# A change to a kernel

A Trainium2 kernel in raw Bass. Each change is traced through the code before it is run; then its result is given, and at the end why.

## The inputs

From the reference program:

~~~python
kernel_name = 'mk_decoder_postln_d2_seqx_r8_69ee01'
~~~

The reference program's inputs, by name, type and shape:

~~~text
x: float32 [32, 128, 128]
ctx_1024: float32 [32, 128, 128]
L0_attn_ln1_g: float32 [128]
L0_attn_ln1_b: float32 [128]
L0_attn_Wqkv: float32 [128, 384]
L0_attn_bqkv: float32 [384]
L0_attn_Wo: float32 [128, 128]
L0_attn_bo: float32 [128]
L0_attn_ln2_g: float32 [128]
L0_attn_ln2_b: float32 [128]
L0_attn_W1: float32 [128, 512]
L0_attn_b1: float32 [512]
L0_attn_W2: float32 [512, 128]
L0_attn_b2: float32 [128]
L0_xattn_W_Q: float32 [16, 128, 8]
L0_xattn_W_K: float32 [16, 128, 8]
L0_xattn_W_V: float32 [16, 128, 8]
L0_xattn_g_w: float32 [128, 128]
L0_xattn_g_b: float32 [128]
L0_xattn_out_w: float32 [128, 128]
L0_xattn_out_b: float32 [128]
L0_ffn_norm1_w: float32 [128]
L0_ffn_norm2_w: float32 [128]
L0_ffn_wq: float32 [128, 128]
L0_ffn_wk: float32 [128, 128]
L0_ffn_wv: float32 [128, 128]
L0_ffn_wo: float32 [128, 128]
L0_ffn_router_w: float32 [128, 8]
L0_ffn_sh_gate: float32 [128, 256]
L0_ffn_sh_up: float32 [128, 256]
L0_ffn_sh_down: float32 [256, 128]
L0_ffn_e_gate: float32 [8, 128, 256]
L0_ffn_e_up: float32 [8, 128, 256]
L0_ffn_e_down: float32 [8, 256, 128]
L1_attn_inW_f: float32 [512, 128]
L1_attn_convW_f: float32 [256, 1, 4]
L1_attn_convB_f: float32 [256]
L1_attn_xpW_f: float32 [40, 256]
L1_attn_dtW_f: float32 [256, 8]
L1_attn_dtB_f: float32 [256]
L1_attn_Alog_f: float32 [256, 16]
L1_attn_Dp_f: float32 [256]
L1_attn_outW_f: float32 [128, 256]
L1_attn_inW_b: float32 [512, 128]
L1_attn_convW_b: float32 [256, 1, 4]
L1_attn_convB_b: float32 [256]
L1_attn_xpW_b: float32 [40, 256]
L1_attn_dtW_b: float32 [256, 8]
L1_attn_dtB_b: float32 [256]
L1_attn_Alog_b: float32 [256, 16]
L1_attn_Dp_b: float32 [256]
L1_attn_outW_b: float32 [128, 256]
L1_xattn_W_Q: float32 [128, 128]
L1_xattn_W_K: float32 [128, 128]
L1_xattn_W_V: float32 [128, 128]
L1_xattn_W_O: float32 [128, 128]
L1_ffn_w_gate: float32 [384, 128]
L1_ffn_w_up: float32 [384, 128]
L1_ffn_w_down: float32 [128, 384]
~~~

## The kernel

This version passes the check below. Parts that the changes do not touch are left out, as marked.

~~~python
from contextlib import ExitStack
import numpy as np
import concourse.bass as bass
from concourse import mybir
ALU = mybir.AluOpType
ACT = mybir.ActivationFunctionType
F32 = mybir.dt.float32
BF16 = mybir.dt.bfloat16
U32 = mybir.dt.uint32
AX_X = mybir.AxisListType.X
B, T, D = 32, 128, 128
G = 4
NG = B // G
GT = G * T
BANK = 512
H, HD = 16, D // 16
QUAD = 32
NJ = T // QUAD
NK = H // NJ
# ... lines 20 to 30 left out
    def sb(self, name, shape, dt=F32):
        return self.stack.enter_context(self.nc.sbuf_tensor(f"{self.stage}_{name}", shape, dt))
    def ps(self, name, shape, dt=F32):
        return self.stack.enter_context(self.nc.psum_tensor(f"{self.stage}_{name}", shape, dt))
    def sem(self, name):
        semaphore = self.nc.alloc_semaphore(f"{self.stage}_{name}")
        COUNTED.append(semaphore)
        return semaphore
class Steps:
    def __init__(self, engine, sem, base=0, per_loop=0):
        self.engine, self.sem, self.base, self.n, self.per_loop = engine, sem, base, 0, per_loop
    def then(self, instruction):
        instruction.then_inc(self.sem, 1)
        self.n += 1
    def settle(self):
        self.engine.wait_ge(self.sem, self.base + self.n)
    def settle_apart(self, passed):
        self.settle()
        self.engine.sem_inc(passed, 1)
    def closed(self):
        assert self.n == self.per_loop, f"the loop's body has {self.n} steps"
# ... lines 52 to 54 left out
    steps.then(nc.vector.scalar_tensor_tensor(out=left, in0=out, scalar=-(q + 1.0), in1=largest, op0=ALU.mult, op1=ALU.add))
# ... lines 56 to 58 left out
    steps.then(nc.vector.scalar_tensor_tensor(out=out, in0=left, scalar=1.0 / q, in1=out, op0=ALU.mult, op1=ALU.add))
# ... lines 60 to 68 left out
def bn(ap, *dims):
    return bass.AP(ap.tensor, ap.offset, [ap.ap[0]] + [list(d) for d in dims])
def spread(ap, n):
    return bass.AP(ap.tensor, ap.offset, list(ap.ap) + [[0, n]])
def repeat(ap, n):
    return bass.AP(ap.tensor, ap.offset, [ap.ap[0], [0, n]] + list(ap.ap[1:]))
# ... lines 75 to 100 left out
    def root(self, nc, pool, c, n):
        pool.wait_ge(self.var_ready, n + 1)
        nc.gpsimd.tensor_tensor(self.rstd[:], self.var[:], c.minus_half[:], ALU.pow).then_inc(self.rstd_ready, 1)
    def apply(self, nc, dve, x, out, n, done):
        dve.wait_ge(self.rstd_ready, n + 1)
        for b in range(G):
            r = self.rstd[:, b:b + 1]
            if self.rms:
                nc.vector.tensor_scalar(out(b), x[:, b, :], r, None, ALU.mult).then_inc(done, 1)
            else:
                nc.vector.tensor_scalar(out(b), x[:, b, :], self.moments[:, b, 0:1], r, ALU.subtract, ALU.mult).then_inc(done, 1)
class Parts:
    SLOTS = 8
    ROWS = 7 * HD
    STEPS = 4
    HALF = 64
# ... lines 117 to 123 left out
        self.qT = m.sb("qT", [T, 2, H // 2, T], BF16)
        self.kT = m.sb("kT", [T, 2, H // 2, T], BF16)
# ... lines 126 to 162 left out
def all_steps(engine, before, step, after=2):
# ... lines 164 to 170 left out
def attention(nc, stage, x_all, y_all, c, p, rope):
    PAIRS, HALF, NS, SLOTS, RING = H // 2, 64, 3, 6, 3
    with ExitStack() as stack:
        m = Mem(nc, stack, stage)
        NP = 4 if rope else 2
        w_qk = m.sb("w_qk", [D, NP, D])
        w_v = m.sb("w_v", [D, D])
        w_o = m.sb("w_o", [D, D])
        gain = m.sb("gain", [D, 2])
        before = Norm(m, "before", rms=not rope)
# ... lines 181 to 187 left out
        v_wide = m.sb("v_wide", [T, 2, G, H, QUAD])
        top = m.sb("top", [T, 2, 2, PAIRS])
# ... lines 190 to 195 left out
        inv = m.sb("inv", [T, H])
        att = m.sb("att", [T, 2 * G, D])
        attT = m.sb("attT", [D, GT])
# ... lines 199 to 208 left out
        ps_s = m.ps("ps_s", [T, 2, NJ, T])
        ps_e = m.ps("ps_e", [T, 2, NJ, T])
        ps_o = m.ps("ps_o", [128, BANK])
        ps_u = m.ps("ps_u", [T, BANK])
        ps_r = m.ps("ps_r", [128, 2, BANK])
        loaded = m.sem("loaded")
# ... lines 215 to 217 left out
        filled = [m.sem(f"filled{bank}") for bank in range(2)]
        taken = [m.sem(f"taken{bank}") for bank in range(2)]
# ... lines 220 to 237 left out
        inv_ready = m.sem("inv_ready")
        att_ready = m.sem("att_ready")
        y_done = m.sem("y_done")
        dve_steps = m.sem("dve_steps")
        block = stack.enter_context(nc.Block())
        LAG_E, LAG_V, LAG_U, LAG_O, LEAD = 4, 5, 6, 2, 2
        FIRST, LAST = -LEAD * G, B + 2 * G
# ... lines 245 to 316 left out
        ALL_LOADED = 16 * p["n_loads"]
        @block.tensor
        def _(pe):
            def fill(key, emit):
                bank, n = AT[key]
                if n > 0:
                    pe.wait_ge(taken[bank], n)
                emit(ps_r[:, bank, :]).then_inc(filled[bank], 1)
            def turn_x(n):
                pe.wait_ge(xn_ready, (n + 1) * G)
                def emit(dst):
                    for b in range(G):
                        last = nc.tensor.transpose(dst[:, b * T:(b + 1) * T], xn[:, b, :], c.ident[:])
                    return last
                fill(("x", n), emit)
            def project(name, n, which):
                if which == 0:
                    bank, at = AT[("x", n)]
                    pe.wait_ge(taken[bank], at + 1)
                    if n == 0:
                        pe.wait_ge(loaded, ALL_LOADED)
                fill((name, n), lambda dst: nc.tensor.matmul(dst, w_qk[:, which, :], xnT[:, n % RING, :], start=True, stop=True))
            def values_in(n):
                def emit(dst):
                    for b in range(G):
                        last = nc.tensor.matmul(dst[:, b * D:(b + 1) * D], xnT[:, n % RING, b * T:(b + 1) * T], w_v[:], start=(b == 0), stop=(b == G - 1), skip_group_check=True)
                    return last
                fill(("v", n), emit)
# ... lines 345 to 382 left out
            def values(b):
# ... lines 384 to 409 left out
            def turn_att(n):
                pe.wait_ge(att_ready, (n + 1) * G)
                def emit(dst):
                    for b in range(G):
                        last = nc.tensor.transpose(dst[:, b * T:(b + 1) * T], att[:, n % 2 * G + b, :], c.ident[:])
                    return last
                fill(("a", n), emit)
            def output(n):
                bank, at = AT[("a", n)]
                pe.wait_ge(taken[bank], at + 1)
                def emit(dst):
                    for b in range(G):
                        last = nc.tensor.matmul(dst[:, b * D:(b + 1) * D], attT[:, b * T:(b + 1) * T], w_o[:], start=(b == 0), stop=(b == G - 1), skip_group_check=True)
                    return last
                fill(("o", n), emit)
# ... lines 425 to 590 left out
        def _(dve):
# ... lines 592 to 638 left out
            def add_x(n):
                bank, at = AT[("o", n)]
                dve.wait_ge(filled[bank], at + 1)
                rows = slice(n * G, (n + 1) * G)
                nc.vector.tensor_tensor(y_all[:, rows, :], ps_r[:, bank, :].rearrange("p (g d) -> p g d", g=G), x_all[:, rows, :], ALU.add).then_inc(taken[bank], 1)
# ... lines 644 to 674 left out
U = 2
def gelu_ffn(nc, stage, x_all, y_all, c, p):
    F = 4 * D
    KF = F // 128
    with ExitStack() as stack:
# ... lines 680 to 685 left out
        before = [Norm(m, f"before{u}") for u in range(U)]
        after = [Norm(m, f"after{u}") for u in range(U)]
# ... lines 688 to 691 left out
        total = m.sb("total", [T, U, G, D])
        ps_a = m.ps("ps_a", [D, U, GT])
        ps_h = m.ps("ps_h", [128, 4, GT])
        ps_y = m.ps("ps_y", [T, U, G, D])
        loaded = m.sem("loaded")
# ... lines 697 to 703 left out
        total_ready = m.sem("total_ready")
        x_ready = m.sem("x_ready")
        dve_steps = m.sem("dve_steps")
        pool_steps = m.sem("pool_steps")
        block = stack.enter_context(nc.Block())
        ALL_LOADED = 16 * 6
# ... lines 710 to 721 left out
        def _(pe):
            pe.wait_ge(loaded, ALL_LOADED)
            def turn(i):
                for u in range(U):
                    for b in range(G):
                        pe.wait_ge(yn_ready, (i * U + u) * G + b + 1)
                        last = nc.tensor.transpose(ps_a[:, u, b * T:(b + 1) * T], yn[:, u, b, :], c.ident[:])
                    last.then_inc(yn_turned, 1)
# ... lines 730 to 750 left out
        def _(act):
            act.wait_ge(loaded, ALL_LOADED)
            def copy_turned(i):
                for u in range(U):
                    act.wait_ge(yn_turned, i * U + u + 1)
                    nc.scalar.activation(ynT[:, u, :], ps_a[:, u, :], ACT.Identity, bias=gain[:, 1:2], scale=gain[:, 0:1]).then_inc(ynT_ready, 1)
# ... lines 757 to 785 left out
        def _(dve):
# ... lines 787 to 807 left out
            HALF = 2 * U * G
# ... lines 809 to 814 left out
def retention(nc, stage, x_all, ctx_dram, c, p):
    with ExitStack() as stack:
# ... lines 817 to 819 left out
        w_o = m.sb("w_o", [D, D])
# ... lines 821 to 825 left out
        xg = m.sb("xg", [T, G, D])
        ctx = m.sb("ctx", [T, G, D])
# ... lines 828 to 831 left out
        v_wide = m.sb("v_wide", [T, G, H, D])
# ... lines 833 to 843 left out
        after = Norm(m, "after")
        ps_s = m.ps("ps_s", [T, NJ, NK, T])
        ps_t = m.ps("ps_t", [T, 2, BANK])
        ps_a = m.ps("ps_a", [T, BANK])
        ps_o = m.ps("ps_o", [T, 3, D])
        loaded = m.sem("loaded")
        arrived = [m.sem(f"arrived{b}") for b in range(G)]
        padded = m.sem("padded")
# ... lines 852 to 860 left out
        scores_ready = m.sem("scores_ready")
# ... lines 862 to 871 left out
        x_ready = m.sem("x_ready")
        dve_steps = m.sem("dve_steps")
        pool_steps = m.sem("pool_steps")
        block = stack.enter_context(nc.Block())
        LOADS = ((w_qg[:, 0:D], p["w_q"]), (w_qg[:, D:2 * D], p["w_g"]), (w_kv[:, 0:D], p["w_k"]), (w_kv[:, D:2 * D], p["w_v"]),
                 (w_o[:], p["w_o"]), (b_g[:], all_rows(p["b_g"])), (b_o[:], all_rows(p["b_o"])),
                 (cos[:], p["cos"]), (sin[:], p["sin"]), (decay[:], p["decay"]))
        ALL_LOADED = 16 * len(LOADS)
# ... lines 880 to 899 left out
        def _(pe):
            pe.wait_ge(loaded, ALL_LOADED)
            def scores(i, b):
                pe.wait_ge(turn_taken, (i * G + b) * 2 + 2)
                if exists(i, b - 1):
                    pe.wait_ge(sim_ready, (i * G + b) * NJ)
                for two in range(NJ // 2):
                    for k in range(NK):
                        for j in (2 * two, 2 * two + 1):
                            r = slice(j % 2 * parts.HALF, j % 2 * parts.HALF + parts.ROWS)
                            pair = 2 * k + two
                            last = nc.tensor.matmul(ps_s[:, j, k, :], parts.kT[r, b % 2, pair, :], parts.qT[r, b % 2, pair, :],
                                                    start=(k == 0), stop=(k == NK - 1), skip_group_check=True)
                            if k == NK - 1:
                                last.then_inc(scores_ready, 1)
# ... lines 915 to 923 left out
            def values(i, b):
                for j in range(NJ):
                    pe.wait_ge(sim_ready, (i * G + b) * NJ + j + 1)
                    for k in range(NK):
                        h = head_at(j, k)
                        r = slice(k * QUAD, (k + 1) * QUAD)
                        last = nc.tensor.matmul(ps_o[r, 0, :], v_wide[:, b % G, h, r], sim[:, b % 2, j, k, :],
                                                start=(j == 0), stop=(j == NJ - 1), skip_group_check=True)
                last.then_inc(pv_ready, 1)
# ... lines 933 to 1018 left out
        def _(dve):
# ... lines 1020 to 1095 left out
            peeled, per_loop = steps.n, p["dve_steps"]
# ... lines 1097 to 1107 left out
def moe(nc, stage, x_all, y_all, c, p):
    E, F = 8, 256
    KF = F // 128
    ORDER = [E] + list(range(E))
    with ExitStack() as stack:
# ... lines 1113 to 1119 left out
        before = Norm(m, "before", rms=True)
        after = Norm(m, "after")
# ... lines 1122 to 1128 left out
        shifted = m.sb("shifted", [T, G, E])
# ... lines 1130 to 1134 left out
        at = m.sb("at", [T, G, 2])
# ... lines 1136 to 1149 left out
        loaded = m.sem("loaded")
# ... lines 1151 to 1165 left out
        exp_ready = m.sem("exp_ready")
# ... lines 1167 to 1169 left out
        x_ready = m.sem("x_ready")
        dve_steps = m.sem("dve_steps")
        passed = m.sem("passed")
        block = stack.enter_context(nc.Block())
        LOADS = ((w_gate[:, 0:E, :], p["e_gate"].rearrange("e d f -> d e f")), (w_gate[:, E, :], p["sh_gate"]),
# ... lines 1175 to 1178 left out
        ALL_LOADED = 16 * len(LOADS)
# ... lines 1180 to 1191 left out
        def _(pe):
            pe.wait_ge(loaded, ALL_LOADED)
            def turn(n):
                for b in range(G):
                    pe.wait_ge(yn_ready, n * G + b + 1)
                    last = nc.tensor.transpose(ps_a[:, b * T:(b + 1) * T], yn[:, b, :], c.ident[:])
                last.then_inc(yn_turned, 1)
# ... lines 1199 to 1238 left out
        def _(act):
            act.wait_ge(loaded, ALL_LOADED)
            def copy_turned(n, after_group):
                act.wait_ge(yn_turned, n + 1)
                if after_group is not None:
                    act.wait_ge(up_ready, (after_group + 1) * (NE * KF))
                nc.scalar.activation(ynT[:], ps_a[:], ACT.Copy, scale=gain[:, 0:1]).then_inc(ynT_ready, 1)
# ... lines 1246 to 1267 left out
            def group(i, more):
                at_i = bass.ds(i * G, G)
                nc.gpsimd.tensor_tensor(skip[:], x_all[:, at_i, :], y_all[:, at_i, :], ALU.add).then_inc(skip_ready, 1)
                if more:
                    before.root(nc, pool, c, i + 1)
                after.root(nc, pool, c, i)
# ... lines 1274 to 1278 left out
        def _(dve):
# ... lines 1280 to 1406 left out
            HEAD, per_loop = p["steps"]
# ... lines 1408 to 1419 left out
    def __init__(self, base, bank=0):
        self.base, self.bank, self.n = base, bank, 0
# ... lines 1422 to 1424 left out
def mamba(nc, stage, x_all, c, p):
    DT, N, R, W = 2, 16, D // 16, 4
    PAD = W - 1
    TP = T + PAD
    C2 = 2
    CH = N // C2
    S = CH * DT
    SLOTS = 4
# ... lines 1433 to 1436 left out
    with ExitStack() as stack:
# ... lines 1438 to 1448 left out
        xg = m.sb("xg", [T, G, D])
        xT = m.sb("xT", [D, 2, G, TP])
# ... lines 1451 to 1472 left out
        total = m.sb("total", [T, G, D])
        after = Norm(m, "after")
        ps_b = m.ps("ps_b", [128, 2, 2, C2, G // 2, T])
        ps_y = m.ps("ps_y", [128, 2, GT])
        ps_t = m.ps("ps_t", [128, 2, BANK])
        loaded = m.sem("loaded")
        prepared = m.sem("prepared")
        a_ready = m.sem("a_ready")
        group_in = m.sem("group_in")
        filled = m.sem("filled")
        taken = m.sem("taken")
# ... lines 1484 to 1500 left out
        total_ready = m.sem("total_ready")
        x_ready = m.sem("x_ready")
        dve_steps = m.sem("dve_steps")
        block = stack.enter_context(nc.Block())
        LOADS = []
# ... lines 1506 to 1519 left out
        ALL_LOADED = 16 * len(LOADS)
        PRO = 15
        PER = 2 * 10 + 2
        PREPARED = 5 + len(LOG1P_PAIRS) + 2 * DT
        ALL_TAKEN = 2
# ... lines 1525 to 1532 left out
        def fillings_before(d, s, more=True):
# ... lines 1534 to 1587 left out
        def _(pe):
            pe.wait_ge(loaded, ALL_LOADED)
            pe.wait_ge(prepared, PREPARED)
            def fill(f, emit):
                seq, bank = f.next()
                pe.wait_ge(taken, seq + 1)
                emit(ps_t[:, bank, :]).then_inc(filled, 1)
                return seq
            def turn_x(f, n):
                pe.wait_ge(group_in, n * 16 + 16)
                def emit(dst):
                    for b in range(G):
                        last = nc.tensor.transpose(dst[:, b * T:(b + 1) * T], xg[:, b, :], c.ident[:])
                    return last
# ... lines 1602 to 1614 left out
            def bc_dt(f, d):
                def emit(dst):
                    for t in range(DT):
                        last = nc.tensor.matmul(dst[0:R + 2 * N, :], w_bc[:, d, t, :], u[:, d, t, :], start=(t == 0), stop=(t == DT - 1))
                    return last
# ... lines 1620 to 1623 left out
            def b_columns(f, d):
                def emit(dst):
                    for at in range(G):
                        for t in range(DT):
                            for odd in range(2):
                                last = nc.tensor.matmul(dst[odd * HT:(odd + 1) * HT, at * N:(at + 1) * N], half_of(u, d, t, at, odd), w_bc[:, d, t, R:R + N],
                                                        start=(t == 0), stop=(t == DT - 1), skip_group_check=True)
                    return last
                fill(f, emit)
            def turn_du(f, d, t):
                def emit(dst):
                    for at in range(G):
                        for odd in range(2):
                            last = nc.tensor.matmul(dst[odd * HT:(odd + 1) * HT, at * 128:(at + 1) * 128], half_of(du, d, t, at, odd), c.ident[:],
                                                    start=True, stop=True, skip_group_check=True)
                    return last
# ... lines 1640 to 1670 left out
            def output(f, n, part):
# ... lines 1672 to 1767 left out
        def _(act):
# ... lines 1769 to 1773 left out
            def take(f, emit):
                seq, bank = f.next()
# ... lines 1776 to 1779 left out
            def copy_x(f):
                def emit(src):
                    src = src.rearrange("p (g t) -> p g t", g=G)
                    nc.scalar.copy(xT[:, 0, :, PAD:TP], src)
                    back = bn(src[:, 0, T - 1:T], (T, G), (-1, T))
                    return nc.scalar.copy(xT[:, 1, :, PAD:TP], back)
# ... lines 1786 to 1799 left out
            def softplus(f, steps, d, t, n):
# ... lines 1801 to 1803 left out
                if t == DT - 1:
                    act.wait_ge(taken, f.base + f.n + ALL_TAKEN)
# ... lines 1806 to 1866 left out
            steps = Steps(act, act_steps)
# ... lines 1868 to 1884 left out
        def _(pool):
            pool.memset(xT[:, :, :, 0:PAD], 0.0).then_inc(prepared, 1)
# ... lines 1887 to 1890 left out
            def spread_b(d, set_chunk):
                chunk = set_chunk % CH
                column = spread(b_col[:, d, :, chunk * C2:(chunk + 1) * C2], HT)
                one = bn(halves[:, 0:1], (0, G), (0, C2), (1, HT))
# ... lines 1895 to 1898 left out
            def group(i, more, first=False):
                for d in range(2):
                    head = d == 0 or more
                    for s in range(S):
# ... lines 1903 to 1905 left out
                        if s % DT == 0:
                            ahead = s // DT + DIAG_AHEAD
                            if ahead == CH and head:
                                pool.wait_ge(taken, taken_by(i, fillings_before(d, AT_BC + 1, more)))
# ... lines 1910 to 1916 left out
                        if s == AT_ROOT and d == 0 and not first:
                            after.root(nc, pool, c, i - 1)
            pool.wait_ge(prepared, PREPARED)
            pool.wait_ge(taken, 1 + 2 * DT + 2 + ALL_TAKEN)
# ... lines 1921 to 1927 left out
            after.root(nc, pool, c, NG - 1)
        @block.vector
        def _(dve):
            dve.wait_ge(loaded, ALL_LOADED)
            for d in range(2):
                nc.vector.tensor_tensor(w_tap[:, d, :, :], w_tap[:, d, :, :], repeat(w_in[:, d, 0:DT * 128], W), ALU.mult).then_inc(prepared, 1)
            nc.vector.tensor_tensor(halves[:], c.ident[:, 0:HT], c.ident[:, HT:T], ALU.add).then_inc(halves_made, 1)
# ... lines 1935 to 1952 left out
            def gating(d, n):
                dve.wait_ge(y_done, (n + 1) * CH)
                src = lambda t: t.rearrange("p r (g t) -> p (r g) t", g=G)
                dst = g[:, d, :, :, :].rearrange("p r g t -> p (r g) t") if d == 0 else bn(g[:, d, 0, 0, T - 1:T], (T, 2 * G), (-1, T))
                nc.vector.tensor_tensor(dst, src(ps_y[:]), src(sz[:, d, :, :]), ALU.mult).then_inc(g_ready, 1)
            def total_of(steps, n, copied):
                dve.wait_ge(taken, copied)
                nc.vector.tensor_tensor(total[:], half[:], x_all[:, bass.ds(n * G, G), :], ALU.add).then_inc(total_ready, 1)
                dve.wait_ge(total_ready, n + 1)
                after.take_moments(nc, steps, total[:])
            def finish(n):
                after.apply(nc, dve, total[:], lambda b: x_all[:, bass.ds(n * G + b, 1), :], n, x_ready)
                dve.wait_ge(x_ready, n * G + G)
            def group(i, more, steps, first=False):
                for d in range(2):
                    head = d == 0 or more
                    nd = 1 - d
                    for s in range(S):
# ... lines 1971 to 1979 left out
                        if head:
                            if s in AT_LOG:
                                log1p(steps, i * 2 + d + 1, s - AT_LOG[0])
                            if s == AT_LOG[-1]:
                                deltas(nd)
                        if d == 0 and not first:
                            if s == AT_TOTAL:
                                total_of(steps, i - 1, taken_by(i, fillings_before(0, AT_OUT + 1, more)))
                            if s == AT_FINISH:
                                finish(i - 1)
            HEAD = len(LOG1P_PAIRS)
            FIRST, per_loop = 2 * HEAD, 2 * HEAD + 2 * G
            steps = Steps(dve, dve_steps)
            for part in range(len(AT_LOG)):
                log1p(steps, 0, part)
            deltas(0)
            assert steps.n == HEAD
            steps = Steps(dve, dve_steps, HEAD)
            group(0, True, steps, first=True)
            assert steps.n == FIRST
            for i in range(1, NG - 1):
                steps = Steps(dve, dve_steps, i * per_loop + HEAD + FIRST - per_loop, per_loop)
                group(i, True, steps)
                steps.closed()
            steps = Steps(dve, dve_steps, (NG - 1) * per_loop + HEAD + FIRST - per_loop)
            group(NG - 1, False, steps)
            gating(1, NG * 2 - 1)
            total_of(steps, NG - 1, taken_by(NG - 1, fillings_before(1, S, False) + 1))
            finish(NG - 1)
def cross_attention(nc, stage, x_all, ctx_dram, c, p):
# ... lines 2010 to 2016 stand in the diff
        w_q = m.sb("w_q", [D, PADDED])
        w_k = m.sb("w_k", [D, PADDED])
        w_v = m.sb("w_v", [D, D])
        w_o = m.sb("w_o", [D, D])
        xg = m.sb("xg", [T, G, D])
        ctx = m.sb("ctx", [T, G, D])
        xT = m.sb("xT", [D, GT])
# ... lines 2024 to 2040 stand in the diff
        padded = m.sem("padded")
        filled = m.sem("filled")
        taken = m.sem("taken")
# ... lines 2044 to 2049 stand in the diff
        v_taken = m.sem("v_taken")
        values_ready = m.sem("values_ready")
        att_ready = m.sem("att_ready")
        out_ready = m.sem("out_ready")
        total_ready = m.sem("total_ready")
        x_ready = m.sem("x_ready")
        dve_steps = m.sem("dve_steps")
        block = stack.enter_context(nc.Block())
        LOADS = ((w_q[:, 0:D], p["w_q"]), (w_k[:, 0:D], p["w_k"]), (w_v[:], p["w_v"]), (w_o[:], p["w_o"]))
# ... lines 2059 to 2246 stand in the diff
    KF = F // 128
    PIECE = KF * GT
    RING = 4
    UP_EARLY = 5
    with ExitStack() as stack:
        m = Mem(nc, stack, stage)
        w_quant = m.sb("w_quant", [128, 3, F])
        w_T = m.sb("w_T", [128, 3, F])
        magic = m.sb("magic", [128, 2])
        amax_part = m.sb("amax_part", [128, 5])
        amax = m.sb("amax", [128, 5])
        scale = m.sb("scale", [128, 5])
        inv = m.sb("inv", [128, 5])
        inv_swish = m.sb("inv_swish", [128, 1])
        scale_both = m.sb("scale_both", [128, 1])
        amax_in = m.sb("amax_in", [128, 2, NG * KF])
        amax_left = m.sb("amax_left", [128, 2])
        amax_piece = m.sb("amax_piece", [128, 2, NG])
        xq = m.sb("xq", [T, 2, G, D])
        xqT = m.sb("xqT", [D, 2, GT])
        gate = m.sb("gate", [128, NG, KF, GT])
        up = m.sb("up", [128, NG, KF, GT])
        sig = m.sb("sig", [128, RING, PIECE])
        hidden = m.sb("hidden", [128, 2, KF, GT])
        total = m.sb("total", [T, 2, G, D])
        res = m.sb("res", [T, 2, G, D])
        after = [Norm(m, f"after{u}") for u in range(2)]
        ps_x = m.ps("ps_x", [128, 2, BANK])
        ps_f = m.ps("ps_f", [128, 2, KF, GT])
        loaded = m.sem("loaded")
# ... lines 2277 to 2300 left out
        total_ready = m.sem("total_ready")
        res_ready = m.sem("res_ready")
        stored = [m.sem(f"stored{u}") for u in range(2)]
        dve_steps = m.sem("dve_steps")
# ... lines 2305 to 2312 left out
        def _(sp):
            sp.dma_start(w_quant[:], c.w_rounded).then_inc(loaded, 16)
# ... lines 2315 to 2320 left out
        def _(pe):
            pe.wait_ge(loaded, 16)
            for n in range(3):
                for k in range(KF):
                    last = nc.tensor.transpose(ps_f[:, 0, n, k * 128:(k + 1) * 128], w_quant[:, n, k * 128:(k + 1) * 128], c.ident[:])
            last.then_inc(w_turned, 1)
            def turn_x(n):
                pe.wait_ge(xq_ready, n + 1)
                for b in range(G):
                    last = nc.tensor.transpose(ps_x[:, n % 2, b * T:(b + 1) * T], xq[:, n % 2, b, :], c.ident[:])
# ... lines 2331 to 2338 left out
            def project_down(n):
                pe.wait_ge(hidden_ready, n + 1)
                if n >= 2:
                    pe.wait_ge(total_ready, n - 1)
                for b in range(G):
                    for k in range(KF):
                        last = nc.tensor.matmul(ps_x[:, n % 2, b * D:(b + 1) * D], hidden[:, n % 2, k, b * T:(b + 1) * T], w_T[:, W_DOWN, k * 128:(k + 1) * 128],
                                                start=(b == 0 and k == 0), stop=(b == G - 1 and k == KF - 1), skip_group_check=True)
# ... lines 2347 to 2356 left out
        def _(act):
            act.wait_ge(w_turned, 1)
            nc.scalar.copy(w_T[:], ps_f[:, 0, :, 0:F]).then_inc(wT_ready, 1)
            def copy_x(n):
                act.wait_ge(xq_turned, n + 1)
                nc.scalar.copy(xqT[:, n % 2, :], ps_x[:, n % 2, :]).then_inc(xqT_ready, 1)
            def copy_ff(n):
                for w, dst in ((W_GATE, gate), (W_UP, up)):
                    for k in range(KF):
                        act.wait_ge(ff_ready, n * 2 * KF + w * KF + k + 1)
                        nc.scalar.copy(dst[:, n, k, :], ps_f[:, w, k, :]).then_inc(ff_taken, 1)
            def sigmoid(n):
# ... lines 2369 to 2374 left out
                nc.scalar.activation(s, s, ACT.Identity, bias=magic[:, 0:1], scale=65536.0).then_inc(sig_steps, 1)
                act.wait_ge(sig_steps, 2 * n + 2)
                nc.scalar.activation(s, s, ACT.Identity, bias=magic[:, 1:2]).then_inc(sig_ready, 1)
            def round_up(n):
                nc.scalar.activation(up_of(n), up_of(n), ACT.Identity, bias=magic[:, 0:1], scale=column_of(inv, A_UP)).then_inc(up_shifted, 1)
                act.wait_ge(up_shifted, n + 1)
                nc.scalar.activation(up_of(n), up_of(n), ACT.Identity, bias=magic[:, 1:2]).then_inc(up_ready, 1)
            def round_swish(n):
                nc.scalar.activation(gate_of(n), gate_of(n), ACT.Identity, bias=magic[:, 0:1], scale=inv_swish[:]).then_inc(swish_shifted, 1)
                act.wait_ge(swish_shifted, n + 1)
                nc.scalar.activation(gate_of(n), gate_of(n), ACT.Identity, bias=magic[:, 1:2]).then_inc(swish_rounded, 1)
            def round_hidden(n):
                if n >= 2:
                    act.wait_ge(down_ready, n - 1)
                nc.scalar.activation(hidden_of(n), gate_of(n), ACT.Identity, bias=magic[:, 0:1], scale=column_of(inv, A_OUT)).then_inc(hidden_shifted, 1)
# ... lines 2390 to 2411 left out
        def _(pool):
            for n, columns in enumerate((slice(A_X, A_X + 1), slice(A_UP, A_GATE + 1), slice(A_SWISH, A_SWISH + 1), slice(A_OUT, A_OUT + 1))):
                pool.wait_ge(part_ready, n + 1)
                nc.gpsimd.partition_all_reduce(amax[:, columns], amax_part[:, columns], 128, bass.bass_isa.ReduceOp.max).then_inc(amax_ready, 1)
            for n in range(NG):
                after[n % 2].root(nc, pool, c, n // 2)
        @block.vector
        def _(dve):
            steps = Steps(dve, dve_steps)
# ... lines 2421 to 2425 left out
            def round_x(n):
# ... lines 2427 to 2431 left out
                nc.vector.tensor_scalar(xq[:, n % 2, :, :], xq[:, n % 2, :, :], MAGIC, column_of(scale, A_X), ALU.subtract, ALU.mult).then_inc(xq_ready, 1)
            def measure(n):
                for w, src in ((W_GATE, gate), (W_UP, up)):
                    for k in range(KF):
                        dve.wait_ge(ff_taken, n * 2 * KF + w * KF + k + 1)
                        nc.vector.tensor_reduce(amax_in[:, 1 - w, n * KF + k:n * KF + k + 1], src[:, n, k, :], AX_X, ALU.max, apply_absolute_value=True).then_inc(ff_measured, 1)
            def round_gate(n):
                steps.then(nc.vector.tensor_scalar(gate_of(n), gate_of(n), column_of(inv, A_GATE), MAGIC, ALU.mult, ALU.add))
                steps.settle()
                nc.vector.tensor_scalar(gate_of(n), gate_of(n), MAGIC, column_of(scale, A_GATE), ALU.subtract, ALU.mult).then_inc(gate_ready, 1)
# ... lines 2442 to 2452 left out
            def add_x(n):
                u = n % 2
                dve.wait_ge(down_ready, n + 1)
                if n >= 2:
                    dve.wait_ge(res_ready, (n - 1) * G)
                nc.vector.scalar_tensor_tensor(out=total[:, u, :, :], in0=ps_x[:, u, :].rearrange("p (g d) -> p g d", g=G), scalar=column_of(scale, A_OUT),
                                               in1=x_all[:, n * G:(n + 1) * G, :], op0=ALU.mult, op1=ALU.add).then_inc(total_ready, 1)
                dve.wait_ge(total_ready, n + 1)
                after[u].take_moments(nc, steps, total[:, u, :, :])
# ... lines 2462 to 2506 left out
def build(nc, a, out):
    with ExitStack() as stack:
        m = Mem(nc, stack, "all")
        c = Consts()
        c.ident = m.sb("ident", [128, 128])
# ... lines 2512 to 2516 left out
        x_all = m.sb("x_all", [T, B, D])
        y_all = m.sb("y_all", [T, B, D])
        c.x_all, c.y_all = x_all, y_all
# ... lines 2520 to 2577 left out
def tables():
# ... lines 2579 to 2589 left out
    scale = (base[None, :] ** power).astype(f)
    ang = np.arange(T, dtype=f)[:, None] * (f(1.0) / f(10000.0) ** (np.arange(HD // 2, dtype=f) / f(HD // 2)))[None, :]
    both = []
# ... lines 2593 to 2615 left out
    orders = [n * D + order for n in range(2) for order in (straight, turned)]
# ... lines 2617 to 2639 left out
~~~

## The check

Each version is built for the chip and then run in the instruction-level simulator with its race detector on. The run must end, and the outputs must be finite and agree with the reference within bounds. A version can fail by a data race, a semaphore race, a deadlock, NaN or inf, wrong values, a read of memory that it has not written, or a refusal by the build. The simulator fills memory that was never written with NaN and refuses most reads of bytes that still belong to an earlier tile.

## Change 1, to the kernel above

~~~diff
--- before.py
+++ after.py
@@ -2010,7 +2010,9 @@
     XH, XD = 8, D // 8
     XK = XH // NJ
     PAIRS = G // 2
+    NP = NG * PAIRS
     N2 = 2 * T
+    E_SLOTS = 3
     with ExitStack() as stack:
         m = Mem(nc, stack, stage)
         PADDED = D + QUAD - XD
@@ -2024,17 +2026,17 @@
         ctxT = m.sb("ctxT", [D, GT])
         qT = m.sb("qT", [T, XK, GT])
         kT = m.sb("kT", [T, XK, GT])
-        v_wide = m.sb("v_wide", [T, G, XH, D])
-        e = m.sb("e", [T, PAIRS, XH, N2])
-        top = m.sb("top", [T, PAIRS, N2])
-        total_e = m.sb("total_e", [T, PAIRS, N2])
-        inv = m.sb("inv", [T, PAIRS, N2])
-        attT = m.sb("attT", [D, GT])
+        v_wide = m.sb("v_wide", [T, 2, G, XH, D])
+        e = m.sb("e", [T, E_SLOTS, XH, N2])
+        half_e = m.sb("half_e", [T, 2, XH // 2, N2])
+        top = m.sb("top", [T, 2, N2])
+        inv = m.sb("inv", [T, 2, N2])
+        attT = m.sb("attT", [D, PAIRS, N2])
         total = m.sb("total", [T, G, D])
         after = Norm(m, "after")
         ps_s = m.ps("ps_s", [T, NJ, XK, N2])
         ps_t = m.ps("ps_t", [T, 2, BANK])
-        ps_o = m.ps("ps_o", [T, BANK])
+        ps_o = m.ps("ps_o", [T, 2, N2])
         ps_y = m.ps("ps_y", [T, BANK])
         loaded = m.sem("loaded")
         group_in = m.sem("group_in")
@@ -2044,6 +2046,8 @@
         scores_ready = m.sem("scores_ready")
         shifted = m.sem("shifted")
         exp_ready = m.sem("exp_ready")
+        half_ready = m.sem("half_ready")
+        sum_ready = m.sem("sum_ready")
         inv_ready = m.sem("inv_ready")
         att_w_ready = m.sem("att_w_ready")
         v_filled = m.sem("v_filled")
@@ -2059,188 +2063,200 @@
         ALL_LOADED = 16 * len(LOADS)
         PER = 6
         ALL_TAKEN = 2
+        FIRST, LAST = -3, NP + 2 * PAIRS
+        pair_at = lambda n: 0 <= n < NP
+        group_at = lambda i: 0 <= i < NG
         @block.sync
         def _(sp):
+            for dst, src in ((xg, x_all), (ctx, ctx_dram)):
+                sp.dma_start(dst[:], src[:, 0:G, :]).then_inc(group_in, 16)
             for dst, src in LOADS:
                 sp.dma_start(dst, src).then_inc(loaded, 16)
-            for dst, src in ((xg, x_all), (ctx, ctx_dram)):
-                sp.dma_start(dst[:], src[:, 0:G, :]).then_inc(group_in, 16)
-            def next_group(i):
+            for i in range(1, NG):
+                sp.wait_ge(filled, (i - 1) * PER + 2)
                 for dst, src in ((xg, x_all), (ctx, ctx_dram)):
-                    sp.dma_start(dst[:], src[:, bass.ds(i * G, G), :]).then_inc(group_in, 16)
-            sp.wait_ge(filled, 2)
-            next_group(1)
-            for i in range(2, NG):
-                sp.wait_ge(filled, i * PER - PER + 2)
-                next_group(i)
+                    sp.dma_start(dst[:], src[:, i * G:(i + 1) * G, :]).then_inc(group_in, 16)
         @block.tensor
         def _(pe):
-            pe.wait_ge(loaded, ALL_LOADED)
-            pe.wait_ge(padded, 3)
-            def fill(seq, bank, emit):
+            def fill(seq, emit):
                 pe.wait_ge(taken, seq + 1)
-                emit(ps_t[:, bank, :]).then_inc(filled, 1)
+                emit(ps_t[:, seq % 2, :]).then_inc(filled, 1)
             def turn(src):
                 def emit(dst):
                     for b in range(G):
                         last = nc.tensor.transpose(dst[:, b * T:(b + 1) * T], src[:, b, :], c.ident[:])
                     return last
                 return emit
-            def turn_in(n, seq, bank):
-                pe.wait_ge(group_in, n * 32 + 32)
-                fill(seq, bank, turn(xg))
-                fill(seq + 1, 1 - bank, turn(ctx))
-            def project(seq, bank):
-                pe.wait_ge(taken, seq + 2 + ALL_TAKEN)
+            def turn_in(i):
+                pe.wait_ge(group_in, i * 32 + 32)
+                fill(i * PER, turn(xg))
+                fill(i * PER + 1, turn(ctx))
+            def project(i):
+                pe.wait_ge(taken, i * PER + 2 + ALL_TAKEN)
                 for o, (w, src) in enumerate(((w_q, xT), (w_q, xT), (w_k, ctxT), (w_k, ctxT))):
                     k = o % 2
-                    fill(seq + 2 + o, (bank + o) % 2, lambda dst: nc.tensor.matmul(dst, w[:, k * XD:k * XD + T], src[:], start=True, stop=True))
-            def values_in():
+                    fill(i * PER + 2 + o, lambda dst: nc.tensor.matmul(dst, w[:, k * XD:k * XD + T], src[:], start=True, stop=True))
+            def values_in(i):
+                if i >= 3:
+                    pe.wait_ge(total_ready, i - 2)
+                pe.wait_ge(taken, i * PER + 2 + ALL_TAKEN)
                 for b in range(G):
                     last = nc.tensor.matmul(ps_y[:, b * D:(b + 1) * D], ctxT[:, b * T:(b + 1) * T], w_v[:],
                                             start=(b == 0), stop=(b == G - 1), skip_group_check=True)
                 last.then_inc(v_filled, 1)
-            def scores(i, pair, first=False):
-                if not (first and pair == 0):
-                    pe.wait_ge(shifted, i * PAIRS + pair)
-                for n in range(2):
-                    t = slice((pair * 2 + n) * T, (pair * 2 + n + 1) * T)
+            def scores(n):
+                i, pair = n // PAIRS, n % PAIRS
+                if pair == 0:
+                    pe.wait_ge(taken, (i + 1) * PER + ALL_TAKEN)
+                if n > 0:
+                    pe.wait_ge(shifted, n)
+                for b in range(2):
+                    t = slice((pair * 2 + b) * T, (pair * 2 + b + 1) * T)
                     for k in range(XK):
                         for j in range(NJ):
                             r = slice(j * QUAD, j * QUAD + XD)
-                            last = nc.tensor.matmul(ps_s[:, j, k, n * T:(n + 1) * T], kT[r, k, t], qT[r, k, t],
-                                                    start=(n == 0 and k == 0), stop=(n == 1 and k == XK - 1), skip_group_check=True)
+                            last = nc.tensor.matmul(ps_s[:, j, k, b * T:(b + 1) * T], kT[r, k, t], qT[r, k, t],
+                                                    start=(b == 0 and k == 0), stop=(b == 1 and k == XK - 1), skip_group_check=True)
                 last.then_inc(scores_ready, 1)
-            def values(i, pair):
-                pe.wait_ge(att_w_ready, i * PAIRS + pair + 1)
-                for n in range(2):
-                    b = pair * 2 + n
+            def sum_heads(n):
+                pe.wait_ge(half_ready, n + 1)
+                if n > 0:
+                    pe.wait_ge(inv_ready, n)
+                for j in range(XH // 2):
+                    last = nc.tensor.matmul(ps_o[:, 1, :], c.ident[:], half_e[:, n % 2, j, :], start=(j == 0), stop=(j == XH // 2 - 1), skip_group_check=True)
+                last.then_inc(sum_ready, 1)
+            def values(n):
+                i, pair = n // PAIRS, n % PAIRS
+                if pair == 0:
+                    pe.wait_ge(v_taken, i + 1)
+                pe.wait_ge(att_w_ready, n + 1)
+                if n > 0:
+                    pe.wait_ge(att_ready, n)
+                for b in range(2):
                     for at in range(XK):
                         for quad in range(NJ):
                             h = quad * XK + at
                             r = slice(quad * QUAD, (quad + 1) * QUAD)
-                            last = nc.tensor.matmul(ps_o[r, b * T:(b + 1) * T], v_wide[:, b, h, r], e[:, pair, h, n * T:(n + 1) * T],
-                                                    start=(b == 0 and at == 0), stop=(b == G - 1 and at == XK - 1), skip_group_check=True)
-                if pair == PAIRS - 1:
-                    last.then_inc(values_ready, 1)
+                            last = nc.tensor.matmul(ps_o[r, 0, b * T:(b + 1) * T], v_wide[:, i % 2, pair * 2 + b, h, r], e[:, n % E_SLOTS, h, b * T:(b + 1) * T],
+                                                    start=(b == 0 and at == 0), stop=(b == 1 and at == XK - 1), skip_group_check=True)
+                last.then_inc(values_ready, 1)
             def output(i):
-                pe.wait_ge(att_ready, i + 1)
+                pe.wait_ge(att_ready, (i + 1) * PAIRS)
+                pe.wait_ge(v_taken, min(i + 2, NG - 1) + 1)
                 for b in range(G):
-                    last = nc.tensor.matmul(ps_y[:, b * D:(b + 1) * D], attT[:, b * T:(b + 1) * T], w_o[:],
+                    last = nc.tensor.matmul(ps_y[:, b * D:(b + 1) * D], attT[:, b // 2, b % 2 * T:(b % 2 + 1) * T], w_o[:],
                                             start=(b == 0), stop=(b == G - 1), skip_group_check=True)
                 last.then_inc(out_ready, 1)
-            def group(i, more, second=False):
-                first = isinstance(i, int) and i == 0
-                seq = i * PER + PER
-                pe.wait_ge(taken, seq + ALL_TAKEN)
-                scores(i, 0, first)
-                if not first:
-                    values(i - 1, 1)
-                if not first and not second:
-                    pe.wait_ge(total_ready, i - 1)
-                values_in()
-                if more:
-                    turn_in(i + 1, seq, 0)
-                pe.wait_ge(v_taken, i + 1)
-                if not first:
-                    output(i - 1)
-                scores(i, 1)
-                values(i, 0)
-                if more:
-                    project(seq, 0)
-            turn_in(0, 0, 0)
-            project(0, 0)
-            group(0, True)
-            group(1, True, second=True)
-            for i in range(2, NG - 1):
-                group(i, True)
-            group(NG - 1, False)
-            values(NG - 1, 1)
-            pe.wait_ge(total_ready, NG - 1)
-            output(NG - 1)
+            for n in range(FIRST, LAST + 1):
+                i, even = n // PAIRS, n % PAIRS == 0
+                if pair_at(n + 1):
+                    scores(n + 1)
+                if even and group_at(i - 2):
+                    output(i - 2)
+                if pair_at(n - 2):
+                    values(n - 2)
+                if even and group_at(i + 1):
+                    if i + 1 == 0:
+                        pe.wait_ge(loaded, ALL_LOADED)
+                        pe.wait_ge(padded, 4)
+                    project(i + 1)
+                if not even:
+                    if group_at(i + 1):
+                        values_in(i + 1)
+                    if group_at(i + 2):
+                        turn_in(i + 2)
+                if pair_at(n):
+                    sum_heads(n)
         @block.scalar
         def _(act):
             act.sem_inc(taken, ALL_TAKEN)
-            def copy_out(seq, bank, dst):
+            def copy_out(seq, dst):
                 act.wait_ge(filled, seq + 1)
-                nc.scalar.copy(dst, ps_t[:, bank, :]).then_inc(taken, 1)
-            def copy_turned(seq, bank):
-                copy_out(seq, bank, xT[:])
-                copy_out(seq + 1, 1 - bank, ctxT[:])
-            def copy_projected(seq, bank):
-                for o, dst in enumerate((qT[:, 0, :], qT[:, 1, :], kT[:, 0, :], kT[:, 1, :])):
-                    copy_out(seq + 2 + o, (bank + o) % 2, dst)
-            def exp(i, pair):
-                act.wait_ge(shifted, i * PAIRS + pair + 1)
-                nc.scalar.activation(e[:, pair, :, :], e[:, pair, :, :], ACT.Exp, scale=XD ** -0.5).then_inc(exp_ready, 1)
-            def copy_attention(i):
-                act.wait_ge(values_ready, i + 1)
-                nc.scalar.copy(attT[:], ps_o[:]).then_inc(att_ready, 1)
-            def group(i, more, first=False):
-                seq = i * PER + PER
-                exp(i, 0)
-                if not first:
-                    copy_attention(i - 1)
+                nc.scalar.copy(dst, ps_t[:, seq % 2, :]).then_inc(taken, 1)
+            def exp(n):
+                act.wait_ge(shifted, n + 1)
+                nc.scalar.activation(e[:, n % E_SLOTS, :, :], e[:, n % E_SLOTS, :, :], ACT.Exp, scale=XD ** -0.5).then_inc(exp_ready, 1)
+            def copy_attention(n):
+                act.wait_ge(values_ready, n + 1)
+                nc.scalar.copy(attT[:, n % PAIRS, :], ps_o[:, 0, :]).then_inc(att_ready, 1)
+            def copy_values(i):
                 act.wait_ge(v_filled, i + 1)
-                nc.scalar.copy(bn(v_wide[:, 0, 0, 0:1], (XH * D, G), (D + XD, XH), (1, XD)), ps_y[:].rearrange("p (g h d) -> p g h d", g=G, h=XH))\
+                nc.scalar.copy(bn(v_wide[:, i % 2, 0, 0, 0:1], (XH * D, G), (D + XD, XH), (1, XD)), ps_y[:].rearrange("p (g h d) -> p g h d", g=G, h=XH))\
                     .then_inc(v_taken, 1)
-                if more:
-                    copy_turned(seq, 0)
-                exp(i, 1)
-                if more:
-                    copy_projected(seq, 0)
-            act.wait_ge(padded, 3)
-            copy_turned(0, 0)
-            copy_projected(0, 0)
-            group(0, True, first=True)
-            for i in range(1, NG - 1):
-                group(i, True)
-            group(NG - 1, False)
-            copy_attention(NG - 1)
+            for n in range(FIRST, LAST + 1):
+                i, even = n // PAIRS, n % PAIRS == 0
+                if pair_at(n):
+                    exp(n)
+                if pair_at(n - 2):
+                    copy_attention(n - 2)
+                if even and group_at(i + 1):
+                    for o, dst in enumerate((qT[:, 0, :], qT[:, 1, :], kT[:, 0, :], kT[:, 1, :])):
+                        copy_out((i + 1) * PER + 2 + o, dst)
+                if not even:
+                    if group_at(i + 1):
+                        if i + 1 < 2:
+                            act.wait_ge(padded, 4)
+                        copy_values(i + 1)
+                    if group_at(i + 2):
+                        copy_out((i + 2) * PER, xT[:])
+                        copy_out((i + 2) * PER + 1, ctxT[:])
         @block.gpsimd
         def _(pool):
             pool.memset(w_q[:, D:PADDED], 0.0).then_inc(padded, 1)
             pool.memset(w_k[:, D:PADDED], 0.0).then_inc(padded, 1)
-            pool.memset(v_wide[:], 0.0).then_inc(padded, 1)
-            def group(i, first=False):
-                for pair in range(PAIRS):
-                    pool.wait_ge(inv_ready, i * PAIRS + pair + 1)
-                    nc.gpsimd.tensor_tensor(e[:, pair, :, :], e[:, pair, :, :], repeat(inv[:, pair, :], XH), ALU.mult).then_inc(att_w_ready, 1)
-                if not first:
-                    after.root(nc, pool, c, i - 1)
-            group(0, first=True)
-            for i in range(1, NG):
-                group(i)
-            after.root(nc, pool, c, NG - 1)
+            for slot in range(2):
+                pool.memset(v_wide[:, slot, :, :, :], 0.0).then_inc(padded, 1)
+            def add_half(n):
+                pool.wait_ge(exp_ready, n + 1)
+                if n >= 2:
+                    pool.wait_ge(sum_ready, n - 1)
+                nc.gpsimd.tensor_tensor(half_e[:, n % 2, :, :], e[:, n % E_SLOTS, 0:XH // 2, :], e[:, n % E_SLOTS, XH // 2:XH, :], ALU.add).then_inc(half_ready, 1)
+            def weigh(n):
+                pool.wait_ge(inv_ready, n + 1)
+                nc.gpsimd.tensor_tensor(e[:, n % E_SLOTS, :, :], e[:, n % E_SLOTS, :, :], repeat(inv[:, n % 2, :], XH), ALU.mult).then_inc(att_w_ready, 1)
+            for n in range(FIRST, LAST + 1):
+                i, even = n // PAIRS, n % PAIRS == 0
+                if pair_at(n):
+                    add_half(n)
+                if pair_at(n - 1):
+                    weigh(n - 1)
+                if not even and group_at(i - 2):
+                    after.root(nc, pool, c, i - 2)
         @block.vector
         def _(dve):
-            def pairs(steps, i):
-                for pair in range(PAIRS):
-                    dve.wait_ge(scores_ready, i * PAIRS + pair + 1)
-                    s = ps_s[:].rearrange("p j k n -> p (j k) n")
-                    steps.then(nc.vector.tensor_reduce(top[:, pair, :], s.rearrange("p h n -> p n h"), AX_X, ALU.max))
-                    steps.settle()
-                    nc.vector.tensor_tensor(e[:, pair, :, :], s, repeat(top[:, pair, :], XH), ALU.subtract).then_inc(shifted, 1)
-                    dve.wait_ge(exp_ready, i * PAIRS + pair + 1)
-                    steps.then(nc.vector.tensor_reduce(total_e[:, pair, :], e[:, pair, :, :].rearrange("p h n -> p n h"), AX_X, ALU.add))
-                    steps.settle()
-                    nc.vector.reciprocal(inv[:, pair, :], total_e[:, pair, :]).then_inc(inv_ready, 1)
-            def finish(steps, i):
+            steps = Steps(dve, dve_steps)
+            def shift(n):
+                dve.wait_ge(scores_ready, n + 1)
+                s = ps_s[:].rearrange("p j k n -> p (j k) n")
+                steps.then(nc.vector.tensor_reduce(top[:, n % 2, :], s.rearrange("p h n -> p n h"), AX_X, ALU.max))
+                steps.settle()
+                if n >= E_SLOTS:
+                    dve.wait_ge(values_ready, n - E_SLOTS + 1)
+                nc.vector.tensor_tensor(e[:, n % E_SLOTS, :, :], s, repeat(top[:, n % 2, :], XH), ALU.subtract).then_inc(shifted, 1)
+            def invert(n):
+                dve.wait_ge(sum_ready, n + 1)
+                if n >= 2:
+                    dve.wait_ge(att_w_ready, n - 1)
+                nc.vector.reciprocal(inv[:, n % 2, :], ps_o[:, 1, :]).then_inc(inv_ready, 1)
+            def add_x(i):
                 dve.wait_ge(out_ready, i + 1)
-                nc.vector.tensor_tensor(total[:], ps_y[:].rearrange("p (g d) -> p g d", g=G), x_all[:, bass.ds(i * G, G), :], ALU.add)\
-                    .then_inc(total_ready, 1)
+                if i > 0:
+                    dve.wait_ge(x_ready, i * G)
+                nc.vector.tensor_tensor(total[:], ps_y[:].rearrange("p (g d) -> p g d", g=G), x_all[:, i * G:(i + 1) * G, :], ALU.add).then_inc(total_ready, 1)
                 dve.wait_ge(total_ready, i + 1)
                 after.take_moments(nc, steps, total[:])
-                after.apply(nc, dve, total[:], lambda b: x_all[:, bass.ds(i * G + b, 1), :], i, x_ready)
-                dve.wait_ge(x_ready, i * G + G)
-            PAIR_STEPS, per_loop = 2 * PAIRS, 2 * PAIRS + 2 * G
-            pairs(Steps(dve, dve_steps), 0)
-            for i in range(1, NG):
-                steps = Steps(dve, dve_steps, i * per_loop + PAIR_STEPS - per_loop, per_loop)
-                pairs(steps, i)
-                finish(steps, i - 1)
-                steps.closed()
-            finish(Steps(dve, dve_steps, (NG - 1) * per_loop + PAIR_STEPS), NG - 1)
+            for n in range(FIRST, LAST + 1):
+                i, even = n // PAIRS, n % PAIRS == 0
+                if pair_at(n):
+                    shift(n)
+                if pair_at(n - 1):
+                    invert(n - 1)
+                if even and group_at(i - 3):
+                    after.apply(nc, dve, total[:], lambda b: x_all[:, (i - 3) * G + b:(i - 3) * G + b + 1, :], i - 3, x_ready)
+                if not even and group_at(i - 2):
+                    add_x(i - 2)
+            after.apply(nc, dve, total[:], lambda b: x_all[:, (NG - 1) * G + b:(NG - 1) * G + b + 1, :], NG - 1, x_ready)
+            dve.wait_ge(x_ready, NG * G)
 MAGIC = 1.5 * 2.0 ** 23
 def quant_ffn(nc, stage, x_all, out_dram, c, p):
     F = 3 * 128
~~~

### Trace

1. Hunks in order.
 - Constants: `NP = NG * PAIRS` = 16, `E_SLOTS = 3`.
 - SBUF: `v_wide` gains two slots, `e` has three, `half_e` is new, `total_e` goes, `top` and `inv` are indexed by `n % 2`, `attT` becomes [D, 2, 256].
 - PSUM: `ps_o` becomes [T, 2, 256], with attention in half 0 and the sum over heads in half 1.
 - Semaphores: `half_ready` and `sum_ready` are new.
 - Sync: the input loads move first, then one loop over `i`.
 - PE: one skewed loop over n = -3..20. `fill` picks the bank by `seq % 2`, `sum_heads` is new, and the waits of `values_in` and `output` change.
 - ACT: skewed loop with `copy_attention` per pair and `copy_values`.
 - Pool: one `v_wide` memset per slot (`padded` reaches 4), `add_half`, `weigh`, `root`.
 - DVE: `shift`, `invert`, `add_x`, and `apply` one step later.

2. Space. `ps_s` is 4*2*256*4 = 8192 bytes (four banks), `ps_t` two, `ps_o` 2*256*4 = 2048 bytes (one), `ps_y` one: eight banks in all. SBUF grows by 16384 (`v_wide`) + 8192 (`e`) + 8192 (`half_e`) - 2048 (`total_e`) = 30720 bytes per partition. The printed tensors of this stage stay near 95 KiB, so this growth shows no overflow.

3. Start of the pipeline. n = -3 has i = -2 and is odd: PE runs `turn_in(0)` (seq 0, 1) and ACT copies both. n = -2: `project(0)` waits `taken` 4, which is the initial 2 plus two copies, and seq 2..5 follow. n = -1: `scores(0)` waits 8 (six copies), then `values_in(0)` and `turn_in(1)`. Seq s waits for `taken` s+1, so copy s-2 is done before its bank is reused. No cycle appears. `padded` 4 counts two weight pads and two slots, so `values` has its zero blocks through `v_taken`.

4. Are `xT` and `ctxT` overwritten too early? Copy seq 6 into `xT` needs `filled` 7, which comes after `project(0)` on PE. Copy seq 7 into `ctxT` follows `values_in(0)`, and ACT has also passed `v_filled` 1. The Trainium skill's tensor page says MATMULs start and complete in program order, so both are closed.

5. The `e` slots. `shift(3)` reuses slot 0 and waits `values_ready` 1, so `values(0)` has read it. Slot 0's earlier readers, `add_half(0)` and `weigh(0)`, come before `values(0)` by `att_w_ready` 1. For `half_e`, `add_half(2)` waits `sum_ready` 1. For `inv`, `invert(2)` waits `att_w_ready` 1. These close. Pool operands are all in SBUF, so the new `add_half` is legal there.

6. `ps_o` is one 2048-byte bank holding both halves. Writers: `values(n)` on PE into `ps_o[r, 0, ...]` and `sum_heads(n)` on PE into `ps_o[:, 1, :]`. Readers: `copy_attention` on ACT (half 0) and `invert` on DVE (half 1). The accumulated sums survive, since each PE group finishes before the next one starts in PE order. The question is whether PE can write one half while another engine reads the other.

7. At n = 3, PE issues `scores(4)`, `values(1)`, `values_in(2)`, `turn_in(3)`, `sum_heads(3)`. ACT's `copy_attention(1)` reads half 0 after `values_ready` 2. `sum_heads(3)` waits `half_ready` 4 and `inv_ready` 3, neither of which comes from `copy_attention(1)`. `turn_in(3)` uses seq 18 and 19, needing `taken` 19 and 20, so copies up to seq 17; ACT makes those at n = 2, before `copy_attention(1)`. `half_ready` 4 comes from `exp(3)`, which also precedes `copy_attention(1)` on ACT. Nothing holds PE's write back from ACT's read of the same bank and quadrants.

8. The other half, at n = 2. `invert(1)` on DVE reads half 1 after `sum_ready` 2. PE's `values(0)` waits `v_taken` 1 and `att_w_ready` 1, which depends on `invert(0)` only. So `values(0)` may write half 0 while `invert(1)` reads half 1. `invert` and `copy_attention` are two readers on different engines, also unordered. The Trainium skill's PSUM page says any two different engines on one bank and quadrant collide, at disjoint columns too and reads against reads. This hazard is open on every middle trip.

9. `ps_y`, early trips. `values_in(2)` has no `total_ready` wait and must follow `copy_values(1)`. It waits `taken` 16, meaning copy seq 13, which ACT issues after `copy_values(1)` in its FIFO, so that order holds through ACT's queue. `output(0)` waits `v_taken` 3. `values_in(3)` waits `total_ready` 1, so `add_x(0)` has read the bank.

10. `ps_y`, last trips. `values_in(7)` at n = 13 waits `total_ready` 5. `output(5)` runs at n = 14, and no `values_in` stands at n = 15 because `group_at(8)` is false. `output(6)` at n = 16 waits `att_ready` 14 and `v_taken` `min(8, 7) + 1` = 8. The removed block had `pe.wait_ge(total_ready, NG - 1)` before the last output; no such wait follows now.

11. Does something else order `add_x(5)` before `output(6)`? DVE at n = 15 runs `shift(15)`, `invert(14)`, `add_x(5)`. PE before `output(6)` has waited `inv_ready` 15 (`invert(14)`), `half_ready` 16 (through `shift(15)`) and `att_ready` 14 (through `weigh(13)`). All of these precede `add_x(5)` on DVE. So `output(6)` may overwrite the very columns of `ps_y` that `add_x(5)` reads. `output(7)` at n = 18 stands the same way to `add_x(6)`: `values(15)` needs `invert(15)`, which DVE issues at n = 16, before `add_x(6)` at n = 17.

12. Weighing. At least two places lack an order: the shared `ps_o` bank from n = 2 on, and the same-bytes overwrite of `ps_y` at n = 16 and 18. The missing edges hold on every schedule, though actual overlap depends on timing. Wrong values would be a consequence seen later than the detector's report; no deadlock or unwritten read was found. The forecast is a data race, most likely met first as a PSUM conflict on `ps_o`, otherwise as `output(6)` against `add_x(5)`.

Verdict before the run: it fails with a data race (chance of passing: 5 in 100).

### Result

The version failed with a data race.

~~~text
PsumBankConflict: PSUM bank conflict (core 0): PE WRITE(xat_ps_o) and the earlier DVE READ(xat_ps_o) both use PSUM bank 6, partitions 0-31, and nothing orders them: the earlier instruction is DVE instruction #2768 and engine PE is only synchronized with DVE instructions through #2767.
Prior Instruction I-28199 : DVE Reciprocal wait:S[xat_sum_ready]>=2 out=[dt.float32@xat_inv_set+256:[[512, 128], [1, 256]]] in=[dt.float32@xat_ps_o_set+256:[[512, 128], [1, 256]]]  update:S[xat_inv_ready]++1
Current Instruction I-27122 :  PE Matmult wait:S[xat_att_w_ready]>=1 out=[dt.float32@xat_ps_o_set:[[512, 32], [1, 128]]] in=[dt.float32@xat_e_set:[[6144, 128], [1, 128]], dt.float32@xat_v_wide_set:[[8192, 128], [1, 32]]] start_tensor_calc=True stop_tensor_calc=False tile_size=(128, 32) tile_position=(0, 0) 
~~~

## Trying a fix

Step 8 found it: the Reciprocal waiting `sum_ready` 2 is `invert(1)`, instruction #2768, and the Matmult waiting `att_w_ready` 1 is `values(0)`. PE is synchronized only through #2767. Steps 7, 10 and 11 hold too; step 7's bank sharing and the missing `ps_y` waits are mended as well.

~~~diff
--- before.py
+++ after.py
@@ -2123,4 +2123,6 @@
                 if n > 0:
                     pe.wait_ge(inv_ready, n)
+                if n >= 2:
+                    pe.wait_ge(att_ready, n - 1)
                 for j in range(XH // 2):
                     last = nc.tensor.matmul(ps_o[:, 1, :], c.ident[:], half_e[:, n % 2, j, :], start=(j == 0), stop=(j == XH // 2 - 1), skip_group_check=True)
@@ -2130,4 +2132,5 @@
                 if pair == 0:
                     pe.wait_ge(v_taken, i + 1)
+                pe.wait_ge(inv_ready, min(n + 2, NP))
                 pe.wait_ge(att_w_ready, n + 1)
                 if n > 0:
@@ -2143,4 +2146,6 @@
             def output(i):
                 pe.wait_ge(att_ready, (i + 1) * PAIRS)
+                if i > 0:
+                    pe.wait_ge(total_ready, i)
                 pe.wait_ge(v_taken, min(i + 2, NG - 1) + 1)
                 for b in range(G):
@@ -2256,5 +2261,4 @@
                 if not even and group_at(i - 2):
                     add_x(i - 2)
-            after.apply(nc, dve, total[:], lambda b: x_all[:, (NG - 1) * G + b:(NG - 1) * G + b + 1, :], NG - 1, x_ready)
             dve.wait_ge(x_ready, NG * G)
 MAGIC = 1.5 * 2.0 ** 23
~~~

On `ps_o`, `values(n)` now follows `invert(n + 1)` and `sum_heads(n)` follows `copy_attention(n - 2)`, so each half is read before the other is written; `output(i)` follows `add_x(i - 1)`. The loop already runs `apply` for group 7 at n = 20, so the repeated call goes and `x_ready` ends at 32. Every awaited increment needs only earlier PE work, so a deadlock looks unlikely; left-out lines are the remaining risk. Chance of passing: 88 in 100.

The patched version passed the check.

The pass confirms the repair as a whole; its hunks were not tried apart, and it was not run on a chip. The waits cure both overlaps: each `ps_o` half is read before PE writes the other, and `output(6)` and `output(7)` follow the reads of `ps_y`. Given up is PE writing one half while the other is read. No run called for dropping the repeated `apply` call.

## Why change 1 failed

The rule is in the message itself, and the Trainium skill's PSUM page agrees: two engines collide per bank and quadrant, disjoint columns included. The page reports `PSUM_COLLISION` and mostly wrong data for the colliding reader, so a run on a chip can go wrong whenever the two accesses overlap in time (not run).

Before the change `ps_o` held attention alone, read by ACT only, and `pe.wait_ge(total_ready, NG - 1)` guarded the last `output`.

The trace in hindsight. Step 8 decided it: it named the reported pair. Step 7's pair recounts correctly; the run stopped before reaching it, and the patched version adds an edge for it.

Steps 10 and 11 named a second fault, `output(6)` over `add_x(5)` in `ps_y`, and likewise `output(7)` over `add_x(6)`. It recounts correctly, but no run showed it. The patched version lacks it: `pe.wait_ge(total_ready, i)` makes `output(6)` wait for `total_ready` 6 and `output(7)` for 7.

Step 2's "near 95 KiB" is rough: the printed tensors of the stage sum to 92288 bytes, 90.1 KiB, without `Norm`, whose lines are left out.

The trace missed that trip 20 already applies group 7, which change 1's trailing `after.apply` repeats; the repeat writes the same values from `total`. Whether the check would have refused it was not run.

To carry over. When a change packs two tiles into the same 32-partition quadrants of one 2 KiB PSUM bank, check that each PE write to one tile is ordered against the other tile's reads, and, where the two tiles are read by different engines, check those reads against each other.
